# A change to a kernel

A Trainium2 kernel in raw Bass. Each change is traced through the code before it is run; then its result is given, and at the end why.

## The inputs

From the reference program:

~~~python
kernel_name = 'mk_gps_d2_gnn_r16_07cff4'
~~~

The reference program's inputs, by name, type and shape:

~~~text
x: float32 [3125, 256]
src: int32 [50000]
dst: int32 [50000]
L0_gnn_weight: float32 [256, 256]
L0_gnn_attn_l: float32 [4, 64]
L0_gnn_attn_r: float32 [4, 64]
L0_mix_w_qkv: float32 [768, 256, 5]
L0_mix_bn_gamma: float32 [768]
L0_mix_bn_beta: float32 [768]
L0_mix_w_dw: float32 [768, 1, 5]
L0_mix_w_pw: float32 [768, 32, 1]
L0_mix_w_res: float32 [256, 512, 1]
L0_mix_b_res: float32 [256]
L0_ffn_W_gat: float32 [256, 16]
L0_ffn_att_src: float32 [4, 4]
L0_ffn_att_dst: float32 [4, 4]
L0_ffn_b_gat: float32 [16]
L0_ffn_ln_gamma: float32 [16]
L0_ffn_ln_beta: float32 [16]
L0_ffn_W1: float32 [4, 256, 512]
L0_ffn_b1: float32 [4, 512]
L0_ffn_W2: float32 [4, 512, 256]
L0_ffn_b2: float32 [4, 256]
L0_ffn_edge_index: int32 [2, 65536]
L1_gnn_W_w: float32 [256, 256]
L1_gnn_W_b: float32 [256]
L1_gnn_a: float32 [256]
L1_mix_Wq: float32 [256, 256]
L1_mix_bq: float32 [256]
L1_mix_Wk: float32 [256, 256]
L1_mix_bk: float32 [256]
L1_mix_Wv: float32 [256, 256]
L1_mix_bv: float32 [256]
L1_mix_Wo: float32 [256, 256]
L1_mix_bo: float32 [256]
L1_mix_W1: float32 [256, 1024]
L1_mix_b1: float32 [1024]
L1_mix_W2: float32 [1024, 256]
L1_mix_b2: float32 [256]
L1_mix_ln1_g: float32 [256]
L1_mix_ln1_b: float32 [256]
L1_mix_ln2_g: float32 [256]
L1_mix_ln2_b: float32 [256]
L1_ffn_Wr: float32 [256, 8]
L1_ffn_W1s: float32 [256, 1024]
L1_ffn_b1s: float32 [1024]
L1_ffn_W2s: float32 [1024, 256]
L1_ffn_b2s: float32 [256]
L1_ffn_W1p: float32 [8, 256, 1024]
L1_ffn_b1p: float32 [8, 1024]
L1_ffn_W2p: float32 [8, 1024, 256]
L1_ffn_b2p: float32 [8, 256]
~~~

## The kernel

This version passes the check below. Parts that the changes do not touch are left out, as marked.

~~~python
import math
import numpy as np
import concourse.bass as bass
from concourse import mybir
from contextlib import ExitStack
FP32 = mybir.dt.float32
FP16 = mybir.dt.float16
BF16 = mybir.dt.bfloat16
I32 = mybir.dt.int32
ALU = mybir.AluOpType
ACT = mybir.ActivationFunctionType
AX = mybir.AxisListType
N = 3125
P = 125
NT = N // P
D = 256
K2 = D // 128
CH = 4 * P
NCH = N // CH
BIG = 1e30
# ... lines 21 to 24 left out
KB = 32
COLS0 = 512
COLS1 = 400
BC = 16
# ... lines 29 to 37 left out
    def sb(self, name, shape, dt=FP32):
        return self.scope.enter_context(self.nc.sbuf_tensor(name, shape, dt))
# ... lines 40 to 54 left out
class Arena:
    def __init__(self, all_, size):
        self.all, self.size, self.used = all_, size, 0
    def take(self, name, shape, dt=FP32):
        words = -(-math.prod(shape[1:]) * (4 if dt in (FP32, I32) else 2) // 4)
        lo = self.used
        self.used += words
        assert self.used <= self.size, name
        piece = self.all[:shape[0], lo:lo + words]
        if dt is not FP32:
            piece = piece.bitcast(dt)
        return piece if len(shape) == 2 else piece.rearrange("p (a b) -> p a b", a=shape[1])
class Loads:
    def __init__(self, m, name):
        self.sem, self.all = m.sem(name), 0
# ... lines 70 to 94 left out
    m.X = m.sb("X", [P, NT * D])
    m.ident = m.sb("ident", [128, 128])
    m.ps = [m.keep.enter_context(nc.psum_tensor(f"bank{i}", [128, 512], FP32)) for i in range(8)]
# ... lines 98 to 114 left out
    turned, moved = m.sem(tag + "_turned"), m.sem(tag + "_moved")
    xt = m.XT[:, :].rearrange("p (k n) -> p k n", k=K2)
# ... lines 117 to 168 left out
        self.loads, self.stored = Loads(m, tag + "_loaded"), Loads(m, tag + "_stored")
        self.w_ready, self.made, self.kept = m.sem(tag + "_w_ready"), m.sem(tag + "_made"), m.sem(tag + "_kept")
# ... lines 171 to 189 left out
        st = m.sb(tag + "_stats", [P, NT * 6])
        mean, var, tmp, rstd = (m.sb(tag + x, [P, NT]) for x in ("_mean", "_var", "_tmp", "_rstd"))
# ... lines 192 to 214 left out
            def root(act):
                act.wait_ge(var_ready, 1)
                act.sqrt(var[:, :], var[:, :]).then_inc(std_ready, 1)
            turn_tiles(m, block, tag, normed, root, product)
class Gnn0Nodes(NodeProduct):
    H, C = 4, 64
# ... lines 221 to 226 left out
        self.table = m.sb("g0_table", [P, NT * self.ROW])
# ... lines 228 to 233 left out
        m, H = self.m, self.H
# ... lines 235 to 242 left out
        w, att, prod, H = self.w, self.att, self.prod, self.H
# ... lines 244 to 256 left out
    H, C = 4, 64
    def __init__(self, m):
        H, C = self.H, self.C
# ... lines 260 to 266 left out
        self.loads, self.rows = Loads(m, "g0_idx_loaded"), Loads(m, "g0_rows")
# ... lines 268 to 279 left out
    def logits(self, dve):
        e, tot = self.e, self.tot
        dve.wait_ge(self.rows.sem, 16 * 2 * NT)
        dve.tensor_tensor(e[:, :, :], self.al[:, :, :], self.near[:, :, D:], ALU.add)
        dve.drain()
        dve.scalar_tensor_tensor(e[:, :, :], e[:, :, :], 0.01, e[:, :, :], ALU.mult, ALU.max)
        dve.drain()
        dve.tensor_reduce(tot[:, :], e[:, :, :], AX.X, ALU.max)
        dve.drain()
        wide = tot[:, :].unsqueeze(2).broadcast_to((P, NT, self.H))
        dve.tensor_tensor(e[:, :, :], e[:, :, :], wide, ALU.subtract).then_inc(self.e_ready, 1)
# ... lines 291 to 293 left out
    def sums(self, dve):
        m, H, C, e, tot, near, mix = self.m, self.H, self.C, self.e, self.tot, self.near, self.mix
        wide = tot[:, :].unsqueeze(2).broadcast_to((P, NT, H))
        dve.wait_ge(self.e_exp, 1)
        dve.tensor_reduce(tot[:, :], e[:, :, :], AX.X, ALU.add)
        dve.drain()
        dve.reciprocal(tot[:, :], tot[:, :])
        dve.drain()
        dve.tensor_tensor(e[:, :, :], e[:, :, :], wide, ALU.mult)
        dve.drain()
        heads = near[:, :, 0:D].rearrange("p t (h c) -> p t h c", h=H)
        for t in range(NT):
            dve.tensor_tensor(heads[:, t], heads[:, t],
                              e[:, t, :].unsqueeze(2).broadcast_to((P, H, C)), ALU.mult)
        dve.drain()
        dve.tensor_reduce(mix[:, :, :], near[:, :, 0:D].rearrange("p t (h c) -> p t c h", h=H), AX.X, ALU.add)
        dve.drain()
        x4 = m.X[:, :].rearrange("p (t h c) -> p t h c", t=NT, h=H)
        for h in range(H):
            dve.tensor_tensor(x4[:, :, h, :], x4[:, :, h, :], mix[:, :, :], ALU.add)
# ... lines 314 to 318 left out
        ss_ready, root, ratio, logged, scaled = (m.sem("lg_" + x) for x in ("ss_ready", "root", "ratio", "logged", "scaled"))
# ... lines 320 to 372 left out
OC = 6
def mix0_qkv(m, edges):
    nc, io = m.nc, m.io
    wq = m.sb("q0_w", [128, K2, OC * 128])
    gb = m.sb("q0_gb", [128, 2, OC])
    st = m.sb("q0_st", [128, OC, (NCH + 1) * 6])
    mv = m.sb("q0_mv", [128, OC, 2])
    sc = m.sb("q0_sc", [128, OC])
    sh = m.sb("q0_sh", [128, OC])
    loads = Loads(m, "q0_loaded")
    made, copied, var_ready, std_ready, affine = (
        m.sem("q0_" + x) for x in ("made", "copied", "var_ready", "std_ready", "affine"))
# ... lines 385 to 452 left out
def mix0_attention(m, routes):
    nc, io = m.nc, m.io
    G = 4
    U = OC * 128
    Z = 2 * U
    GR = Z // 96
# ... lines 459 to 461 left out
    ks = m.sb("a0_ks", [P, G * GR])
# ... lines 463 to 473 left out
    s1, s2, s3, s4, s5, s6 = (m.sb(f"a0_s{i}", [P, G]) for i in range(6))
    loads = Loads(m, "a0_loaded")
# ... lines 476 to 668 left out
    last = dve.scalar_tensor_tensor(r, q, -float(cols), pos, ALU.mult, ALU.add)
# ... lines 670 to 707 left out
        self.cols, self.nb = cols, cols // BC
# ... lines 709 to 712 left out
        self.H = H
# ... lines 714 to 733 left out
        halves = self.tmp[:, :].bitcast(BF16)
        self.hi = [halves[:, i * 1024:i * 1024 + 512].rearrange("p (t b) -> p t b", b=KB) for i in range(2)]
        self.lo = [halves[:, i * 1024 + 512:(i + 1) * 1024].rearrange("p (t b) -> p t b", b=KB) for i in range(2)]
# ... lines 737 to 742 left out
        self.loads = Loads(m, tag + "_in")
# ... lines 744 to 757 left out
    def wide(x):
        return x.rearrange("p c (e two) -> p c e two", two=2)
# ... lines 760 to 850 left out
        before = self.H3[:, at(t, BC), :]
# ... lines 852 to 895 left out
        diff, sums = self.q, self.r
# ... lines 897 to 916 left out
        m, nb = self.m, self.nb
# ... lines 918 to 959 left out
        bank = self.m.ps[g]
# ... lines 961 to 1035 left out
def nodes_of(table, lo=0):
# ... lines 1037 to 1039 left out
        self.H = H
        self.ke = m.sb(tag + "_ke", [128, ed.cols, H])
        self.cont = m.sb(tag + "_cont", [128, ed.cols])
        self.pen = m.sb(tag + "_pen", [128, ed.cols + 1])
        self.lo = m.sb(tag + "_lo", [P, NT])
        self.hi = m.sb(tag + "_hi", [P, NT])
        self.has = m.sb(tag + "_has", [P, NT])
class SpreadLogits:
    def __init__(self, m, tag, ed, sp_, table, logits):
        H, cols = sp_.H, ed.cols
        self.m, self.ed, self.sp_, self.table, self.logits = m, ed, sp_, table, logits
# ... lines 1051 to 1057 left out
        self.loads, self.rows, self.back = (Loads(m, tag + x) for x in ("_bounds_loaded", "_rows_placed", "_raw_loaded"))
# ... lines 1059 to 1082 left out
    def positions(self, dve):
        sp_, ed, cols, first, dst = self.sp_, self.ed, self.ed.cols, self.first, self.dst
        E = 128 * cols
# ... lines 1086 to 1104 left out
    def spread(self, dve):
        sp_ = self.sp_
        dve.wait_ge(self.back.sem, 16)
        dve.wait_ge(self.own_sem, 16)
        dve.tensor_copy(self.raw[:, 0, :], self.own[:, :])
        dve.drain()
        for h in range(sp_.H):
            dve.tensor_tensor_scan(sp_.ke[:, :, h], sp_.cont[:, :], self.raw[:, :, h], 0.0, ALU.mult, ALU.add)
def spread_logits(m, tag, ed, sp_, table, logits, beside=lambda block: None):
# ... lines 1114 to 1129 left out
def carry_rows(m, tag, ed, H, F, last, table, beside=None):
    nc, cols = m.nc, ed.cols
    W = H * F + 2 * H
# ... lines 1133 to 1142 left out
        dg_ready, wide, a_ready, expd, wt_ready, turned, back, summed, row_ready, stored = (
            m.sem(tag + x) for x in ("_dg_ready", "_wide", "_a_ready", "_expd", "_wt_ready", "_turned",
                                     "_back", "_summed", "_row_ready", "_stored"))
# ... lines 1146 to 1209 left out
def merge_nodes(m, tag, ed, sp_, H, F, result, carry, agg, den, own_e=None, own_f=None):
    nc, cols = m.nc, ed.cols
    HF = H * F
    W = HF + 2 * H
    GT = 5
# ... lines 1215 to 1223 left out
        use = m.sb(tag + "_use", [P, GT])
# ... lines 1225 to 1311 left out
class GatNodes(NodeProduct):
    H, F = 4, 4
    def __init__(self, m, hg):
        super().__init__(m, "gn", self.H * self.F + 2 * self.H)
        HF, H = self.H * self.F, self.H
# ... lines 1317 to 1322 left out
        io, HF = self.m.io, self.H * self.F
# ... lines 1324 to 1335 left out
        w, H, HF = self.w, self.H, self.H * self.F
# ... lines 1337 to 1348 left out
def gat_edges(m, ed, ex, near, arena, next_edges, next_lists):
    nc, io = m.nc, m.io
    H, F, cols = 4, 4, ed.cols
    HF, W = H * F, H * F + 2 * H
    nb = cols // BC
    m.agg0 = m.sb("agg0", [P, NT, HF])
    with Stage(m):
        last = m.sb("ge_last", [128, W])
        G = near[:, :].rearrange("p (t f) -> p t f", f=HF + H)
        spread = Spread(m, "ge", ed, H)
# ... lines 1359 to 1419 left out
        with Stage(m):
# ... lines 1421 to 1423 left out
            with nc.Block() as block:
                @block.vector
                def _(dve):
# ... lines 1427 to 1435 left out
                    wide = spread.cont[:, :].unsqueeze(2).broadcast_to((128, cols, H))
# ... lines 1437 to 1498 left out
def gates0(m):
    nc, io = m.nc, m.io
    H, E, C = 4, 4, 16
    m.gate0 = m.sb("gate0", [P, NT, E])
    with Stage(m):
        par = m.sb("gt_par", [P, 3, C])
        st = m.sb("gt_st", [P, NT, 6])
        mean, var, tmp = (m.sb("gt_" + x, [P, NT]) for x in ("mean", "var", "tmp"))
# ... lines 1507 to 1511 left out
        loads, low_ready, var_ready, std_ready, s_ready, s_exp = (
            Loads(m, "gt_loaded"), *(m.sem("gt_" + x) for x in ("low_ready", "var_ready", "std_ready", "s_ready", "s_exp")))
        with nc.Block() as block:
# ... lines 1515 to 1526 left out
            def _(dve):
# ... lines 1528 to 1555 left out
                wide = tmp[:, :].unsqueeze(2).broadcast_to((P, NT, E))
# ... lines 1557 to 1573 left out
        FC, self.ring = F // 128, ring
        place = place or m.sb
        self.w1 = [place(f"{tag}_w1_{i}", [128, K2, F]) for i in range(ring)]
        self.w2 = [place(f"{tag}_w2_{i}", [128, FC, D]) for i in range(ring)]
        self.b1 = [place(f"{tag}_b1_{i}", [128, FC]) for i in range(ring)]
# ... lines 1579 to 1588 left out
class Experts0:
    E, FC = 4, 4
# ... lines 1591 to 1593 left out
        self.hT = arena.take("x0_hT", [128, self.FC, CH])
        self.place = [near[:P, 0:NT * D], arena.all[:P, 0:NT * D], arena.all[:P, NT * D:2 * NT * D], m.XN]
        self.y_dram = [m.dram(f"x0_y{e}", [P, NT * D]) for e in range(self.E)]
        self.up, self.acted, self.down, self.kept, self.stored, self.freed = (
            m.sem("x0_" + x) for x in ("up", "acted", "down", "kept", "stored", "freed"))
# ... lines 1599 to 1603 left out
    def store(self, sp):
        for e in range(self.E):
            for c in range(NCH + 1):
                lo, hi = c * 4 * D, min((c + 1) * 4, NT) * D
# ... lines 1608 to 1615 left out
        m, w, FC = self.m, self.w, self.FC
# ... lines 1617 to 1632 left out
    def scalar(self, act, e):
        m, w, FC = self.m, self.w, self.FC
        if e == 0:
            act.sem_inc(self.acted, 4)
        def body(c, nt):
            for f in range(FC):
                act.wait_ge(self.up, c * FC + (e * (NCH + 1) * FC + f + 1))
                act.activation(self.hT[:, f, 0:nt * P], m.ps[f % 4][:, 0:nt * P], ACT.Gelu,
                               bias=w.b1[e][:, f:f + 1]).then_inc(self.acted, 1)
# ... lines 1642 to 1665 left out
def experts(m, tag, w, gates, F, load=None, first=0, lo=0, hi=NCH + 1, beside=None, after_tile=None):
    nc = m.nc
    FC = F // 128
    full = min(hi, NCH)
    per_expert = 4 * (full - lo) + (hi - full)
    with Stage(m):
        hT = m.sb(tag + "_hT", [128, FC, CH])
        y = [m.sb(f"{tag}_y{i}", [P, D]) for i in range(2)]
        landed = {}
        up, acted, down, added, read = (m.sem(f"{tag}_{x}") for x in ("up", "acted", "down", "added", "read"))
# ... lines 1676 to 1680 left out
        with nc.Block() as block:
# ... lines 1682 to 1716 left out
            def _(act):
                act.sem_inc(acted, 4)
                for e in range(len(gates)):
                    i = (first + e) % w.ring
                    def body(c, nt):
                        act.wait_ge(read, e * per_expert + c * 4 + 1)
                        for f in range(FC):
                            act.wait_ge(up, (e * (hi - lo) + c) * FC + f + 1)
                            act.activation(hT[:, f, 0:nt * P], m.ps[f % 4][:, 0:nt * P], ACT.Gelu,
                                           bias=w.b1[i][:, f:f + 1]).then_inc(acted, 1)
# ... lines 1727 to 1749 left out
FF = 1024
SHARED_FIRST = 3
TS = 256
# ... lines 1753 to 1771 left out
        count, before, pos, pick = (m.sb(tag + x, [128, NT, E]) for x in ("_count", "_before", "_pos", "_pick"))
# ... lines 1773 to 1845 left out
def routed_experts(m, r, packed, F):
    nc, tag, TL = m.nc, r.tag, r.tiles
    FC, S = F // 128, TS // 128
    O2, OB1, OB2 = K2 * F, K2 * F + FC * D, K2 * F + FC * D + FC
    assert TL % 2 == 0
    with Stage(m):
        w = [m.sb(f"{tag}_w{i}", [128, OB2 + D]) for i in range(2)]
        w1 = [x[:, 0:O2].rearrange("p (k f) -> p k f", k=K2) for x in w]
# ... lines 1854 to 1856 left out
        hT = [m.sb(f"{tag}_hT{i}", [128, FC, TS]) for i in range(2)]
# ... lines 1858 to 1860 left out
        turned, x_ready, up, acted, down, y_read, y_made = (
            m.sem(f"{tag}_{x}") for x in ("turned", "x_ready", "up", "acted", "down", "y_read", "y_made"))
# ... lines 1863 to 1868 left out
        with nc.Block() as block:
# ... lines 1870 to 1893 left out
            def _(pe):
                def turn(i, j):
                    pe.wait_ge(x_loaded[j], (i - j) * 8 + 16)
                    for k in range(K2):
                        for s in range(S):
                            c = (k * S + s) * 128
                            last = pe.transpose(m.ps[6][:, c:c + 128], xs[j][:, s, k * 128:(k + 1) * 128], m.ident[:, :])
                    last.then_inc(turned, 1)
# ... lines 1902 to 1922 left out
            def _(act):
                act.sem_inc(acted, 4)
                def body(i, j, follows, follow2):
                    act.wait_ge(y_read, i * S + 1)
                    for f in range(FC):
                        act.wait_ge(up, i * FC + f + 1)
                        act.activation(hT[j][:, f, :], m.ps[f % 4][:, 0:TS], ACT.Gelu,
                                       bias=w[j][:, OB1 + f:OB1 + f + 1]).then_inc(acted, 1)
                all_tiles(act, body)
            @block.vector
            def _(dve):
# ... lines 1934 to 1940 left out
                def body(i, j, follows, follow2):
# ... lines 1942 to 1944 left out
                    for s in range(S):
                        dve.wait_ge(down, i * S + s + 1)
# ... lines 1947 to 1950 left out
class Combine:
    R = 8
    def __init__(self, m, r):
        self.m, self.r = m, r
        self.near = [m.sb(f"{r.tag}_near{j}", [P, 2, D]) for j in range(self.R)]
        self.rows = [m.sem(f"{r.tag}_rows{j}") for j in range(self.R)]
        self.free = m.sem(r.tag + "_free")
    def gather(self, pool):
        for t in range(NT):
            if t >= self.R:
                pool.wait_ge(self.free, t - self.R + 1)
            for i in range(2):
                pool.indirect_dma_start(out=self.near[t % self.R][:, i, :], out_offset=None, in_=self.r.y,
                                        in_offset=bass.IndirectOffsetOnAxis(ap=self.r.slot[:, i, t:t + 1], axis=0)
                                        ).then_inc(self.rows[t % self.R], 16)
# ... lines 1966 to 1979 left out
class Gnn1Nodes(NodeProduct):
    H, F = 2, 128
# ... lines 1982 to 1986 left out
        self.bias = m.sb("h1_bias", [128, self.ROW])
# ... lines 1988 to 1999 left out
    def store(self, sp):
# ... lines 2001 to 2006 left out
        sp.wait_ge(self.stored.sem, self.stored.all)
        for i in range(4):
            sp.wait_ge(self.row_stored[i], 16 * len(range(i, NT, 4)))
    def prepare(self, dve):
        w, bias, att, prod, H = self.w, self.bias, self.att, self.prod, self.H
# ... lines 2012 to 2017 left out
        for i in range(2):
            lo = D + H * i
# ... lines 2020 to 2029 left out
    def after(self, dve):
        dve.sem_inc(self.kept, 4)
        def body(t, j):
            dve.wait_ge(self.made, t + 1)
# ... lines 2034 to 2040 left out
def gnn1_edges_mix1(m, ed):
    nc, io = m.nc, m.io
    H, F, cols = 2, 128, ed.cols
    HF, W = D, D + 2 * H
    with Stage(m):
        spread = Spread(m, "he", ed, H)
        result = m.dram("he_result", [128 * cols, W])
        carry = m.dram("he_carry", [128, W + 1])
        last = m.sb("he_last", [128, W])
# ... lines 2050 to 2057 left out
        with nc.Block() as block:
            @block.sync
            def _(sp):
                sp.dma_start(own[:, :, :], m.wh_dram.rearrange("(t p) c -> p t c", p=P)[:, :, 0:HF]).then_inc(own_loaded, 16)
            @block.vector
            def _(dve):
# ... lines 2064 to 2070 left out
                for t in range(NT):
                    for h in range(H):
                        lo = t * D + h * F
                        x = m.X[:, lo:lo + F]
                        dve.scalar_tensor_tensor(x, agg[:, t, h * F:(h + 1) * F], den[:, t, h:h + 1], x, ALU.mult, ALU.add)
                dve.wait_ge(own_loaded, 16)
                dve.drain()
                for t in range(NT):
                    x = m.X[:, t * D:(t + 1) * D]
# ... lines 2080 to 2085 stand in the diff
        self.w1 = m.sb("m1_w1", [128, K2, FF])
        self.w2 = m.sb("m1_w2", [128, FF // 128, D])
        self.bq, self.nbq, self.g1, self.s1 = (m.sb("m1_" + x, [128, K2]) for x in ("bq", "nbq", "g1", "s1"))
        self.b1 = m.sb("m1_b1", [128, FF // 128])
        self.rows = m.sb("m1_rows", [1, 2, D])
# ... lines 2091 to 2097 stand in the diff
        self.k_low = [small.take(f"m1_klow{i}", [P, D]) for i in range(2)]
        self.kp = [small.take(f"m1_kp{i}", [P, D]) for i in range(2)]
        self.v1 = [small.take(f"m1_v1{i}", [P, K2, 129]) for i in range(2)]
        self.bmask = small.take("m1_bmask", [128, 128])
        self.loads_kv, self.loads = Loads(m, "m1_kv_loaded"), Loads(m, "m1_loaded")
        self.made, self.kv_in, self.kv_used, self.kx, self.klow, self.kexp, self.mask_ready, self.kv_ready = (
            m.sem("m1_" + x) for x in ("made", "kv_in", "kv_used", "kx", "klow", "kexp", "mask_ready", "kv_ready"))
# ... lines 2105 to 2130 left out
    def keys_tensor(self, pe):
        m = self.m
        pe.wait_ge(self.loads_kv.sem, self.loads_kv.all)
        for k in range(K2):
            pe.matmul(m.ps[4 + k][:, 0:129], m.zero16[:, 0:128], m.zero16[:, 0:129], start=True, stop=False)
        def keys(t):
            if t >= 2:
                pe.wait_ge(self.kx, t - 1)
            for half, w in ((0, self.wk), (1, self.wv)):
                for k in range(K2):
                    last = pe.matmul(m.ps[t % 2][:P, half * D:(half + 1) * D], m.XT[:, k * N + t * P:k * N + (t + 1) * P],
                                     w[:, k, :], start=k == 0, stop=k == K2 - 1)
            last.then_inc(self.made, 1)
        def outer(t):
            j = t % 2
            pe.wait_ge(self.kv_in, t + 1)
            for k in range(K2):
                last = pe.matmul(m.ps[4 + k][:, 0:129], self.kp[j][:, k * 128:(k + 1) * 128], self.v1[j][:, k, :],
                                 start=False, stop=t == NT - 1)
            last.then_inc(self.kv_used, 1)
        keys(0)
        for t in range(NT):
            if t + 1 < NT:
                keys(t + 1)
            outer(t)
    def keys_scalar(self, act):
        for t in range(NT):
            act.wait_ge(self.klow, t + 1)
            act.activation(self.k_low[t % 2][:, :], self.k_low[t % 2][:, :], ACT.Exp).then_inc(self.kexp, 1)
    def keys_vector(self, dve, between):
        m, bkv = self.m, self.bkv
        dve.wait_ge(self.loads_kv.sem, self.loads_kv.all)
        for j in range(2):
            dve.memset(self.v1[j][:, :, 128:129], 1.0)
        for t in range(NT):
            j = t % 2
            dve.wait_ge(self.made, t + 1)
            if t >= 2:
                dve.wait_ge(self.kv_used, t - 1)
            dve.tensor_tensor(self.k_raw[j][:, :], m.ps[j][:P, 0:D], bkv[:, 0, :], ALU.add)
            dve.tensor_tensor(self.v1[j][:, :, 0:128], m.ps[j][:P, D:2 * D].rearrange("p (k c) -> p k c", k=K2),
                              bkv[:, 1, :].rearrange("p (k c) -> p k c", k=K2), ALU.add)
            dve.drain().then_inc(self.kx, 1)
            dve.tensor_scalar(self.k_low[j][:, :], self.k_raw[j][:, :], 0.0, None, ALU.min)
            dve.drain().then_inc(self.klow, 1)
            dve.wait_ge(self.kexp, t + 1)
            dve.scalar_tensor_tensor(self.kp[j][:, :], self.k_raw[j][:, :], 0.0, self.k_low[j][:, :], ALU.max, ALU.add)
            dve.drain().then_inc(self.kv_in, 1)
            if t == 8:
                between(dve)
        dve.wait_ge(self.kv_used, NT)
        dve.wait_ge(self.mask_ready, 1)
        for k in range(K2):
            dve.tensor_tensor(self.kv[:, k, :], m.ps[4 + k][:, 0:128], self.bmask[:, :], ALU.mult)
            dve.tensor_scalar(self.ks[:, k, :], self.bmask[:, :], m.ps[4 + k][:, 128:129], None, ALU.mult)
        dve.wait_ge(self.loads.sem, self.loads.all)
        dve.tensor_scalar(self.nbq[:, :], self.bq[:, :], -1.0, None, ALU.mult)
        dve.drain().then_inc(self.kv_ready, 1)
def sums_and_mix1(m, ed, spread, result, last):
    nc = m.nc
# ... lines 2191 to 2220 stand in the diff
                def gather(t):
                    j = t % R
                    if t >= R:
                        pool.wait_ge(stored[j], 16 * (t // R))
                    for c in range(BC):
                        pool.indirect_dma_start(out=buf[j][:, c, 0:HF + H], out_offset=None, in_=m.wh_dram,
# ... lines 2227 to 2235 left out
            def _(sp):
# ... lines 2237 to 2239 left out
                edges.sync(sp)
                for t in range(nb):
                    sp.wait_ge(summed, t + 1)
                    sp.dma_start(result.rearrange("(p t) w -> p t w", p=128)[:, t * BC:(t + 1) * BC, :], buf[t % R][:, :, :]
                                 ).then_inc(stored[t % R], 16)
                for j in range(R):
# ... lines 2246 to 2373 stand in the diff
                    mx = v[:, :, HF + H:]
                    lo, hi = t * BC, (t + 1) * BC
                    dve.wait_ge(rows[j], 16 * BC * (t // R + 1))
                    dve.tensor_tensor(g, v[:, :, HF:HF + H], spread.ke[:, lo:hi, :], ALU.add)
                    dve.drain()
                    dve.scalar_tensor_tensor(g, g, 0.2, g, ALU.mult, ALU.max)
                    dve.drain()
                    for h in range(H):
                        dve.tensor_tensor_scan(mx[:, :, h], spread.pen[:, lo:hi], g[:, :, h], top[:, h:h + 1], ALU.add, ALU.max)
                    dve.drain()
                    for h in range(H):
                        back = mx[:, ::-1, h]
                        dve.tensor_tensor_scan(back, spread.pen[:, lo + 1:hi + 1][:, ::-1], back, -BIG, ALU.add, ALU.max)
                    dve.drain()
                    dve.tensor_tensor(g, g, mx, ALU.subtract)
                    dve.tensor_tensor(e[j][:, BC, :], top[:, :], mx[:, 0, :], ALU.subtract)
                    dve.drain()
# ... lines 2391 to 2397 stand in the diff
                    dve.wait_ge(e_exp, t + 1)
                    dve.tensor_scalar(first, first, spread.cont[:, lo:lo + 1], None, ALU.mult)
                    dve.drain()
                    dve.tensor_tensor(last[:, HF:HF + H], last[:, HF:HF + H], first, ALU.mult)
                    dve.drain()
                    for h in range(H):
                        dve.tensor_tensor_scan(v[:, :, HF + h], spread.cont[:, lo:hi], e[j][:, 0:BC, h],
                                               last[:, HF + h:HF + h + 1], ALU.mult, ALU.add)
                    dve.wait_ge(weighted, t * BC + 1)
# ... lines 2407 to 2490 stand in the diff
    E = 8
    with Stage(m):
        wr = m.sb("r1_wr", [128, K2, E])
        s = m.sb("r1_s", [P, NT, E])
        tmp = m.sb("r1_tmp", [P, NT])
# ... lines 2496 to 2499 left out
        loads = Loads(m, "r1_loaded")
        low_ready, made, s_ready, s_exp = (m.sem("r1_" + x) for x in ("low_ready", "made", "s_ready", "s_exp"))
        with nc.Block() as block:
# ... lines 2503 to 2514 left out
            def _(pe):
                pe.wait_ge(loads.sem, 16)
                def body(t, j):
# ... lines 2518 to 2520 left out
                    x.then_inc(made, 1)
                tiles_written_out(NT, 1, body)
            @block.vector
            def _(dve):
                wide = tmp[:, :].unsqueeze(2).broadcast_to((P, NT, E))
                dve.wait_ge(made, NT)
# ... lines 2527 to 2552 left out
def store(m):
    out_stored = m.sem("out_stored")
    with m.nc.Block() as block:
        @block.sync
        def _(sp):
            sp.dma_start(m.io["out"].rearrange("(t p) d -> p t d", p=P),
                         m.X[:, :].rearrange("p (t d) -> p t d", d=D)).then_inc(out_stored, 16)
            sp.wait_ge(out_stored, 16)
def program(nc, io, stop=99):
    m = Net(nc, io)
    with m.keep:
# ... lines 2564 to 2599 left out
        if stop >= 5:
            layer_norm(m, "ln3")
            with Stage(m):
# ... lines 2603 to 2611 left out
                def beside(pool):
                    scatter_nodes(m, routes, pool, placed.sem)
                    pool.wait_ge(placed.sem, placed.all)
# ... lines 2615 to 2618 left out
                    experts(m, "xt", w, [None], FF, lo=SHARED_FIRST, beside=combine.gather, after_tile=combine.add)
        store(m)
def columns(v, cols, pad):
# ... lines 2622 to 2628 left out
def pack_experts(W1, b1, W2, b2):
    E, _, F = W1.shape
# ... lines 2631 to 2655 left out
def kernel(**inputs):
# ... lines 2657 to 2660 left out
    io = {k: nc.dram_tensor("in_" + k, a.shape, mybir.dt.from_np(a.dtype), kind="ExternalInput").ap()
          for k, a in arrays.items()}
    io["out"] = nc.dram_tensor("out", (N, D), FP32, kind="ExternalOutput").ap()
# ... lines 2664 to 2666 left out
~~~

## The check

Each version is built for the chip and then run in the instruction-level simulator with its race detector on. The run must end, and the outputs must be finite and agree with the reference within bounds. A version can fail by a data race, a semaphore race, a deadlock, NaN or inf, wrong values, a read of memory that it has not written, or a refusal by the build. The simulator fills memory that was never written with NaN and refuses most reads of bytes that still belong to an earlier tile.

## Change 1, to the kernel above

~~~diff
--- before.py
+++ after.py
@@ -2080,6 +2080,7 @@
                     dve.scalar_tensor_tensor(x, own[:, t, :], none[:, t:t + 1], x, ALU.mult, ALU.add)
 class Mix1:
     HD = 32
+    WORDS = 3720
     def __init__(self, m, hT):
         self.m = m
         self.wq, self.wo = (m.sb("m1_w" + x, [128, K2, D]) for x in "qo")
@@ -2091,7 +2092,7 @@
         self.norm2 = m.sb("m1_norm2", [P, 2, D])
         self.kv = m.sb("m1_kv", [128, K2, 128])
         self.ks = m.sb("m1_ks", [128, K2, 128])
-        small = Arena(hT, (FF // 128) * CH)
+        small = Arena(hT, self.WORDS)
         self.wk, self.wv = (small.take("m1_w" + x, [128, K2, D]) for x in "kv")
         self.bkv = small.take("m1_bkv", [P, 2, D])
         self.k_raw = [small.take(f"m1_kraw{i}", [P, D]) for i in range(2)]
@@ -2191,30 +2192,35 @@
     H, F, cols = 2, 128, ed.cols
     HF, W = D, D + 2 * H
     FC = FF // 128
+    CT = 2
+    CW = CT * P
     nb = cols // BC
     R = 4
-    assert nb == NCH * R + 1
+    LAST = NT // CT
+    assert nb == NT
     with Stage(m):
-        hT_all = m.sb("m1_hT", [128, FC * CH])
-        hT = hT_all[:, :].rearrange("p (f c) -> p f c", f=FC)
-        x = Mix1(m, hT_all)
+        room = m.sb("m1_room", [128, Mix1.WORDS])
+        hT = room[:, 0:FC * CW].rearrange("p (f c) -> p f c", f=FC)
+        qr, ql, oT = (room[:, (FC + i * K2) * CW:(FC + (i + 1) * K2) * CW].rearrange("p (k c) -> p k c", k=K2) for i in range(3))
+        x = Mix1(m, room)
         edges = SpreadLogits(m, "hs", ed, spread, m.s_dram, m.s_logits)
         buf = [m.sb(f"he_buf{i}", [128, BC, W]) for i in range(R)]
         e = [m.sb(f"he_e{i}", [128, BC + 1, H]) for i in range(R)]
         top = m.sb("he_top", [128, H])
-        qr, ql, oT = hT[:, 0:K2, :], hT[:, K2:2 * K2, :], hT[:, 2 * K2:3 * K2, :]
         xt = m.XT[:, :].rearrange("p (k n) -> p k n", k=K2)
-        yT = lambda c, w: xt[:, :, c * CH:c * CH + w]
-        y = m.sb("m1_y", [P, 4, D])
-        st = m.sb("m1_st", [P, 4, 6])
-        mv = m.sb("m1_mv", [P, 4, 2])
-        rs = m.sb("m1_rs", [P, 2, 4])
+        tiles_of = lambda c: CT if c < LAST else 1
+        width = lambda c: tiles_of(c) * P
+        yT = lambda c: xt[:, :, c * CW:c * CW + width(c)]
+        y1, y2 = (m.sb(f"m1_y{i}", [P, CT, D]) for i in (1, 2))
+        st, mv, rs = ([m.sb(f"m1_{n}{i}", [P, CT] + d) for i in range(2)] for n, d in (("st", [6]), ("mv", [2]), ("rs", [])))
         rows, stored = ([m.sem(f"he_{k}{i}") for i in range(R)] for k in ("rows", "stored"))
         e_ready, e_exp, weighted, summed = (m.sem("he_" + k) for k in ("e_ready", "e_exp", "weighted", "summed"))
-        names = ("q_made", "q_phi", "o_made", "o_ready", "o_made2", "var1", "std1",
-                 "y_ready", "y_turned", "y_moved", "up", "acted", "f_made", "var2", "std2")
+        names = ("q_made", "q_phi", "o_made", "o_ready", "o_made2", "var0", "std0",
+                 "y_ready", "y_turned", "y_moved", "up", "acted", "f_made", "var1", "std1")
         S = {k: m.sem("m2_" + k) for k in names}
-        tiles_of = lambda c: 4 if c < NCH else 1
+        halves = lambda bank, w: bank.rearrange("p (k c) -> p k c", k=2)[:, :, 0:w]
+        two = lambda bank, w, size=CW: halves(bank[:, 0:2 * size], w)
+        out_of = lambda bank, j: bank[:P, j * D:(j + 1) * D]
         with nc.Block() as block:
             @block.gpsimd
             def _(pool):
@@ -2246,128 +2252,129 @@
                     sp.wait_ge(stored[j], 16 * len(range(j, nb, R)))
             @block.tensor
             def _(pe):
-                x.keys_tensor(pe)
-                pe.wait_ge(x.loads.sem, x.loads.all)
-                for c in range(NCH + 1):
-                    nt = tiles_of(c)
-                    w = nt * P
+                def queries(c):
                     for o in range(K2):
                         for k in range(K2):
-                            last_q = pe.matmul(m.ps[o][:, 0:w], x.wq[:, k, o * 128:(o + 1) * 128], yT(c, w)[:, k, :],
-                                               start=k == 0, stop=k == K2 - 1)
-                    last_q.then_inc(S["q_made"], 1)
-                    if c == 0:
-                        pe.wait_ge(x.kv_ready, 1)
+                            done = pe.matmul(two(m.ps[0], width(c))[:, o, :], x.wq[:, k, o * 128:(o + 1) * 128], yT(c)[:, k, :],
+                                             start=k == 0, stop=k == K2 - 1)
+                    done.then_inc(S["q_made"], 1)
+                def values(c):
+                    w = width(c)
                     pe.wait_ge(S["q_phi"], c + 1)
-                    for o in range(K2):
-                        pe.matmul(m.ps[2 + o][:, 0:w], x.kv[:, o, :], qr[:, o, 0:w], start=True, stop=False)
-                        pe.matmul(m.ps[2 + o][:, 0:w], x.kv[:, o, :], ql[:, o, 0:w], start=False, stop=True)
-                        pe.matmul(m.ps[o][:, 0:w], x.ks[:, o, :], qr[:, o, 0:w], start=True, stop=False)
-                        done = pe.matmul(m.ps[o][:, 0:w], x.ks[:, o, :], ql[:, o, 0:w], start=False, stop=True)
+                    for bank, table in ((m.ps[2], x.kv), (m.ps[1], x.ks)):
+                        for o in range(K2):
+                            pe.matmul(two(bank, w)[:, o, :], table[:, o, :], qr[:, o, 0:w], start=True, stop=False)
+                            done = pe.matmul(two(bank, w)[:, o, :], table[:, o, :], ql[:, o, 0:w], start=False, stop=True)
                     done.then_inc(S["o_made"], 1)
+                def output(c):
                     pe.wait_ge(S["o_ready"], c + 1)
-                    for j in range(nt):
-                        t = c * 4 + j
-                        out = m.ps[4 + j][:P, 0:D]
+                    for j in range(tiles_of(c)):
+                        t, out = c * CT + j, out_of(m.ps[6], j)
                         pe.matmul(out, m.ones[0:1, 0:P], x.rows[:, 0, :], start=True, stop=False)
                         pe.matmul(out, m.ident[:P, :P], m.XN[:, t * D:(t + 1) * D], start=False, stop=False)
                         for k in range(K2):
                             done = pe.matmul(out, oT[:, k, j * P:(j + 1) * P], x.wo[:, k, :], start=False, stop=k == K2 - 1)
                     done.then_inc(S["o_made2"], 1)
+                def turn(c):
                     pe.wait_ge(S["y_ready"], c + 1)
                     for k in range(K2):
-                        for j in range(nt):
-                            done = pe.transpose(m.ps[k][:, j * P:(j + 1) * P], y[:, j, k * 128:(k + 1) * 128], m.ident[:P, :P])
+                        for j in range(tiles_of(c)):
+                            done = pe.transpose(two(m.ps[3], width(c))[:, k, j * P:(j + 1) * P], y1[:, j, k * 128:(k + 1) * 128],
+                                                m.ident[:P, :P])
                     done.then_inc(S["y_turned"], 1)
+                def up(c):
                     pe.wait_ge(S["y_moved"], c + 1)
                     for f in range(FC):
-                        if c or f >= 4:
-                            pe.wait_ge(S["acted"], c * FC + f - 3)
+                        if f % 2 == 0 and (c or f >= 4):
+                            pe.wait_ge(S["acted"], c * FC + f - 2)
                         for k in range(K2):
-                            done = pe.matmul(m.ps[f % 4][:, 0:w], x.w1[:, k, f * 128:(f + 1) * 128], yT(c, w)[:, k, :],
-                                             start=k == 0, stop=k == K2 - 1)
+                            done = pe.matmul(two(m.ps[4 + f // 2 % 2], width(c))[:, f % 2, :], x.w1[:, k, f * 128:(f + 1) * 128],
+                                             yT(c)[:, k, :], start=k == 0, stop=k == K2 - 1)
                         done.then_inc(S["up"], 1)
+                def down(c):
                     pe.wait_ge(S["acted"], c * FC + FC)
-                    for j in range(nt):
-                        out = m.ps[4 + j][:P, 0:D]
+                    for j in range(tiles_of(c)):
+                        out = out_of(m.ps[7], j)
                         pe.matmul(out, m.ones[0:1, 0:P], x.rows[:, 1, :], start=True, stop=False)
                         for k in range(K2):
-                            pe.matmul(out[:, k * 128:(k + 1) * 128], yT(c, w)[:, k, j * P:(j + 1) * P], m.ident[:, :],
+                            pe.matmul(out[:, k * 128:(k + 1) * 128], yT(c)[:, k, j * P:(j + 1) * P], m.ident[:, :],
                                       start=False, stop=False)
                         for f in range(FC):
                             done = pe.matmul(out, hT[:, f, j * P:(j + 1) * P], x.w2[:, f, :], start=False, stop=f == FC - 1)
-                        done.then_inc(S["f_made"], 1)
+                    done.then_inc(S["f_made"], 1)
+                x.keys_tensor(pe)
+                pe.wait_ge(x.loads.sem, x.loads.all)
+                queries(0)
+                pe.wait_ge(x.kv_ready, 1)
+                for c in range(LAST + 1):
+                    values(c)
+                    output(c)
+                    if c:
+                        up(c - 1)
+                        down(c - 1)
+                    if c < LAST:
+                        queries(c + 1)
+                    turn(c)
+                up(LAST)
+                down(LAST)
             @block.scalar
             def _(act):
-                x.keys_scalar(act)
-                def weights(t):
+                def weigh(t):
                     j = t % R
                     act.wait_ge(e_ready, t + 1)
                     act.activation(e[j][:, :, :], e[j][:, :, :], ACT.Exp)
                     act.drain().then_inc(e_exp, 1)
-                def weigh(t, columns):
-                    j = t % R
-                    for c in columns:
+                    for c in range(BC):
                         for h in range(H):
                             f = buf[j][:, c, h * F:(h + 1) * F]
                             done = act.activation(f, f, ACT.Copy, scale=e[j][:, c, h:h + 1])
                         done.then_inc(weighted, 1)
-                def hidden(c, w, fs):
-                    for f in fs:
-                        act.wait_ge(S["up"], c * FC + f + 1)
-                        act.activation(hT[:, f, 0:w], m.ps[f % 4][:, 0:w], ACT.Relu, bias=x.b1[:, f:f + 1]
-                                       ).then_inc(S["acted"], 1)
-                def queries(c, w):
+                def queries(c):
+                    w = width(c)
                     act.wait_ge(S["q_made"], c + 1)
                     for o in range(K2):
-                        act.activation(ql[:, o, 0:w], m.ps[o][:, 0:w], ACT.Relu, bias=x.nbq[:, o:o + 1], scale=-1.0)
+                        act.activation(ql[:, o, 0:w], two(m.ps[0], w)[:, o, :], ACT.Relu, bias=x.nbq[:, o:o + 1], scale=-1.0)
                     for o in range(K2):
-                        act.activation(qr[:, o, 0:w], m.ps[o][:, 0:w], ACT.Relu, bias=x.bq[:, o:o + 1])
+                        act.activation(qr[:, o, 0:w], two(m.ps[0], w)[:, o, :], ACT.Relu, bias=x.bq[:, o:o + 1])
                     act.drain()
                     act.activation(ql[:, :, 0:w], ql[:, :, 0:w], ACT.Exp, scale=-1.0).then_inc(S["q_phi"], 1)
-                def turned(c, w):
+                def hidden(c):
+                    w = width(c)
                     act.wait_ge(S["y_turned"], c + 1)
                     for k in range(K2):
-                        act.activation(yT(c, w)[:, k, :], m.ps[k][:, 0:w], ACT.Identity, bias=x.s1[:, k:k + 1],
+                        act.activation(yT(c)[:, k, :], two(m.ps[3], w)[:, k, :], ACT.Identity, bias=x.s1[:, k:k + 1],
                                        scale=x.g1[:, k:k + 1])
                     act.drain().then_inc(S["y_moved"], 1)
+                    for f in range(FC):
+                        act.wait_ge(S["up"], c * FC + f + 1)
+                        act.activation(hT[:, f, 0:w], two(m.ps[4 + f // 2 % 2], w)[:, f % 2, :], ACT.Relu,
+                                       bias=x.b1[:, f:f + 1]).then_inc(S["acted"], 1)
+                def root(c, i):
+                    nt = tiles_of(c)
+                    act.wait_ge(S[f"var{i}"], c + 1)
+                    act.sqrt(rs[i][:, 0:nt], rs[i][:, 0:nt]).then_inc(S[f"std{i}"], 1)
+                x.keys_scalar(act)
                 act.wait_ge(x.kv_ready, 1)
-                for c in range(NCH + 1):
-                    nt = tiles_of(c)
-                    w, t = nt * P, c * R
-                    queries(c, w)
-                    if c == 0:
-                        weights(0)
-                        weigh(0, range(BC))
-                    if nt == 4:
-                        weights(t + 1)
-                        weigh(t + 1, range(BC))
-                    act.wait_ge(S["var1"], c + 1)
-                    act.sqrt(rs[:, 0, 0:nt], rs[:, 0, 0:nt]).then_inc(S["std1"], 1)
-                    if nt == 4:
-                        weights(t + 2)
-                        weigh(t + 2, range(BC))
-                    turned(c, w)
-                    if nt == 4:
-                        hidden(c, w, range(0, 2))
-                        weights(t + 3)
-                        for i in range(4):
-                            weigh(t + 3, range(4 * i, 4 * i + 4))
-                            if i < 3:
-                                hidden(c, w, range(2 * i + 2, 2 * i + 4))
-                        weights(t + 4)
-                        weigh(t + 4, range(BC))
-                    else:
-                        hidden(c, w, range(FC))
-                    act.wait_ge(S["var2"], c + 1)
-                    act.sqrt(rs[:, 1, 0:nt], rs[:, 1, 0:nt]).then_inc(S["std2"], 1)
+                queries(0)
+                for c in range(LAST):
+                    t = c * CT
+                    if c >= 2:
+                        root(c - 2, 1)
+                    weigh(t)
+                    if c:
+                        hidden(c - 1)
+                    root(c, 0)
+                    weigh(t + 1)
+                    queries(c + 1)
+                root(LAST - 2, 1)
+                hidden(LAST - 1)
+                root(LAST, 0)
+                root(LAST - 1, 1)
+                hidden(LAST)
+                weigh(LAST * CT)
+                root(LAST, 1)
             @block.vector
             def _(dve):
-                dve.memset(last[:, 0:HF + H], 0.0)
-                dve.memset(top[:, :], -BIG)
-                x.keys_vector(dve, edges.positions)
-                edges.spread(dve)
-                dve.drain()
                 def logits(t):
                     j = t % R
                     v, g = buf[j], e[j][:, 0:BC, :]
@@ -2391,7 +2398,7 @@
                     dve.tensor_scalar(e[j][:, BC, :], e[j][:, BC, :], spread.cont[:, lo:lo + 1], None, ALU.mult)
                     dve.tensor_copy(top[:, :], mx[:, BC - 1, :])
                     dve.drain().then_inc(e_ready, 1)
-                def first_sums(t):
+                def sums(t):
                     j = t % R
                     v, first = buf[j], e[j][:, BC, :]
                     lo, hi = t * BC, (t + 1) * BC
@@ -2407,84 +2414,83 @@
                     for h in range(H):
                         f = slice(h * F, (h + 1) * F)
                         dve.scalar_tensor_tensor(v[:, 0, f], last[:, f], e[j][:, BC, h:h + 1], v[:, 0, f], ALU.mult, ALU.add)
-                    dve.drain()
-                    row_sums(t, range(1, BC // 2))
-                def row_sums(t, columns):
-                    v = buf[t % R]
-                    for c in columns:
+                    for c in range(1, BC):
+                        dve.drain()
                         dve.wait_ge(weighted, t * BC + c + 1)
-                        dve.scalar_tensor_tensor(v[:, c, 0:HF], v[:, c - 1, 0:HF], spread.cont[:, t * BC + c:t * BC + c + 1],
+                        dve.scalar_tensor_tensor(v[:, c, 0:HF], v[:, c - 1, 0:HF], spread.cont[:, lo + c:lo + c + 1],
                                                  v[:, c, 0:HF], ALU.mult, ALU.add)
-                        dve.drain()
-                def last_sums(t):
-                    row_sums(t, range(BC // 2, BC))
-                    dve.tensor_copy(last[:, 0:HF + H], buf[t % R][:, BC - 1, 0:HF + H])
+                    dve.drain()
+                    dve.tensor_copy(last[:, 0:HF + H], v[:, BC - 1, 0:HF + H])
                     dve.drain().then_inc(summed, 1)
-                def sums(t):
-                    first_sums(t)
-                    last_sums(t)
-                def normal_sums(c, nt, i):
+                def spread_of(c, i):
+                    nt, bank, made = tiles_of(c), m.ps[6 + i], (S["o_made2"], S["f_made"])[i]
+                    dve.wait_ge(made, c + 1)
                     for j in range(nt):
-                        if i:
-                            dve.wait_ge(S["f_made"], c * 4 + j + 1)
-                        dve.bn_stats(st[:, j, :], m.ps[4 + j][:P, 0:D])
+                        dve.bn_stats(st[i][:, j, :], out_of(bank, j))
                     dve.drain()
                     for j in range(nt):
-                        dve.bn_aggr(mv[:, j, :], st[:, j, :])
-                    dve.drain()
-                    dve.tensor_scalar(rs[:, i, 0:nt], mv[:, 0:nt, 1], 1e-5, None, ALU.add).then_inc(S[f"var{i + 1}"], 1)
-                def normalize(c, nt, i):
-                    dve.wait_ge(S[f"std{i + 1}"], c + 1)
-                    dve.reciprocal(rs[:, i, 0:nt], rs[:, i, 0:nt])
+                        dve.bn_aggr(mv[i][:, j, :], st[i][:, j, :])
+                    dve.drain()
+                    dve.tensor_scalar(rs[i][:, 0:nt], mv[i][:, 0:nt, 1], 1e-5, None, ALU.add).then_inc(S[f"var{i}"], 1)
+                def normalize(c, i, y):
+                    nt = tiles_of(c)
+                    dve.wait_ge(S[f"std{i}"], c + 1)
+                    dve.reciprocal(rs[i][:, 0:nt], rs[i][:, 0:nt])
                     dve.drain()
                     for j in range(nt):
-                        dve.tensor_scalar(y[:, j, :], m.ps[4 + j][:P, 0:D], mv[:, j, 0:1], rs[:, i, j:j + 1],
+                        dve.tensor_scalar(y[:, j, :], out_of(m.ps[6 + i], j), mv[i][:, j, 0:1], rs[i][:, j:j + 1],
                                           ALU.subtract, ALU.mult)
                     return dve.drain()
-                def attention(c, w):
+                def attention(c):
+                    w = width(c)
                     dve.wait_ge(S["o_made"], c + 1)
-                    for o in range(K2):
-                        dve.tensor_scalar(ql[:, o, 0:w], m.ps[o][:, 0:w], 1e-6, None, ALU.add)
+                    dve.tensor_scalar(ql[:, :, 0:w], two(m.ps[1], w), 1e-6, None, ALU.add)
                     dve.drain()
                     dve.reciprocal(ql[:, :, 0:w], ql[:, :, 0:w])
                     dve.drain()
-                    for o in range(K2):
-                        dve.tensor_tensor(oT[:, o, 0:w], m.ps[2 + o][:, 0:w], ql[:, o, 0:w], ALU.mult)
+                    dve.tensor_tensor(oT[:, :, 0:w], two(m.ps[2], w), ql[:, :, 0:w], ALU.mult)
                     dve.drain().then_inc(S["o_ready"], 1)
-                def after_attention(c, nt):
-                    dve.wait_ge(S["o_made2"], c + 1)
-                    normal_sums(c, nt, 0)
-                    normalize(c, nt, 0).then_inc(S["y_ready"], 1)
-                def after_feed_forward(c, nt):
+                def after_attention(c):
+                    normalize(c, 0, y1).then_inc(S["y_ready"], 1)
+                def after_feed_forward(c):
+                    nt = tiles_of(c)
                     wide = lambda i: x.norm2[:, i, :].unsqueeze(1).broadcast_to((P, nt, D))
-                    normal_sums(c, nt, 1)
-                    normalize(c, nt, 1)
-                    dve.tensor_tensor(y[:, 0:nt, :], y[:, 0:nt, :], wide(0), ALU.mult)
-                    dve.drain()
-                    dve.tensor_tensor(y[:, 0:nt, :], y[:, 0:nt, :], wide(1), ALU.add)
-                    dve.drain()
-                    xx = m.X[:, c * 4 * D:(c * 4 + nt) * D]
-                    dve.tensor_tensor(xx, y[:, 0:nt, :].rearrange("p j d -> p (j d)"), xx, ALU.add)
-                    dve.drain()
-                logits(0)
-                for c in range(NCH + 1):
-                    nt = tiles_of(c)
-                    w, t = nt * P, c * R
-                    if nt == 4:
-                        logits(t + 1)
+                    normalize(c, 1, y2)
+                    dve.tensor_tensor(y2[:, 0:nt, :], y2[:, 0:nt, :], wide(0), ALU.mult)
+                    dve.drain()
+                    dve.tensor_tensor(y2[:, 0:nt, :], y2[:, 0:nt, :], wide(1), ALU.add)
+                    dve.drain()
+                    xx = m.X[:, c * CT * D:(c * CT + nt) * D]
+                    dve.tensor_tensor(xx, y2[:, 0:nt, :].rearrange("p j d -> p (j d)"), xx, ALU.add)
+                    dve.drain()
+                dve.memset(last[:, 0:HF + H], 0.0)
+                dve.memset(top[:, :], -BIG)
+                x.keys_vector(dve, edges.positions)
+                edges.spread(dve)
+                dve.drain()
+                for c in range(LAST):
+                    t = c * CT
+                    logits(t)
+                    if c >= 2:
+                        after_feed_forward(c - 2)
+                    attention(c)
                     sums(t)
-                    attention(c, w)
-                    if nt == 4:
-                        logits(t + 2)
-                        first_sums(t + 1)
-                    after_attention(c, nt)
-                    if nt == 4:
-                        last_sums(t + 1)
-                        logits(t + 3)
-                        sums(t + 2)
-                        logits(t + 4)
-                        sums(t + 3)
-                    after_feed_forward(c, nt)
+                    spread_of(c, 0)
+                    logits(t + 1)
+                    after_attention(c)
+                    sums(t + 1)
+                    if c:
+                        spread_of(c - 1, 1)
+                after_feed_forward(LAST - 2)
+                attention(LAST)
+                spread_of(LAST, 0)
+                after_attention(LAST)
+                spread_of(LAST - 1, 1)
+                after_feed_forward(LAST - 1)
+                logits(LAST * CT)
+                sums(LAST * CT)
+                spread_of(LAST, 1)
+                after_feed_forward(LAST)
                 dve.tensor_copy(last[:, HF + H:], top[:, :])
 def gates1(m, load_next):
     nc, io = m.nc, m.io
~~~

### Trace

1. The diff, hunk by hunk:
- `WORDS = 3720`. `Arena(hT, self.WORDS)` replaces a 4000-word arena.
- Chunks shrink: `CT = 2`, `CW = 250`, `LAST = 25 // 2 = 12`, so c runs 0..12. Chunk 12 has one tile and width 125.
- `room` holds `hT`, `qr`, `ql`, `oT`. `y` splits into `y1`, `y2`, and `st`, `mv`, `rs` become one per norm. Semaphores are renamed var0/std0 and var1/std1.
- PE: functions `queries` (bank 0), `values` (banks 2, 1), `output` (6), `turn` (3), `up` (4, 5), `down` (7), in a software pipeline.
- ACT: `weigh`, `queries`, `hidden`, `root`, in a new order.
- DVE: whole `sums`, `spread_of`, `normalize`, and a new order with an epilogue.

2. Arena total, in words: wk and wv 1024, bkv 512, k_raw 512, k_low 512, kp 512, v1 2*258 = 516, bmask 128. The sum is 3716, at most 3720. The views need (8 + 6)*250 = 3500, which also fits. SBUF use goes down (4000 to 3720 words, y 1024 to 2*512).

3. Is room reused too early? `qr`, `ql`, `oT` cover words 2000..3500, over k_raw, k_low, kp and v1. ACT runs `act.wait_ge(x.kv_ready, 1)` before `queries(0)`, and kv_ready follows `kv_used >= NT` and the last bmask reads. `attention(0)` and `hidden(0)` come later still. Ordered.

4. Bank halves and start flags. `two(bank, w)` views columns 0..499 as two halves of 250, so it stays inside 512. By the Trainium skill's PSUM page, a start clears the written bits of the whole bank and quadrants. In `queries`, `values`, `up`, `output` and `down`, each half's group ends before the next half's start, and data survive the clear. No partial sum is lost.

5. Bank 0 after the keys: PE `outer(24)` waits `kv_in >= 25`, which DVE issues after its drained reads of banks 0 and 1. So `queries(0)` is safe. Banks 4 and 5 are read for kv and ks before kv_ready, which PE awaits before the loop. In steady state, `queries(c+1)` writes bank 0 after `values(c)` waited for `q_phi >= c+1`, behind ACT's reads.

6. Buffers `ql` and `qr`: ACT `queries(c+1)` overwrites `ql` after `q_made >= c+2`. PE gives that after `output(c)`, which waited `o_ready >= c+1`, behind DVE's drain. `oT`: `attention(c)` writes it after `o_made >= c+1`, issued by PE after `output(c-1)`; the tensor page says matmuls complete in program order. `hT`: `up(c)` follows `down(c-1)`. `y1`: `spread_of(c, 0)` awaits `output(c)`, after `turn(c-1)`. All are closed.

7. Banks 1, 2, 3, 6. `values(c)` rewrites 1 and 2 after `output(c-1)` waited `o_ready >= c`. `turn(c)` rewrites 3 after `up(c-1)` waited `y_moved >= c`. `output(c)` rewrites 6 after `turn(c-1)` waited `y_ready >= c`, issued after `normalize(c-1, 0)` drained. Ordered.

8. Banks 4 and 5. In `up(0)`, f = 0 writes half 0 of bank 4 and increments `up` to 1. f = 1 has no acted wait, since the test is `f % 2 == 0`, and writes half 1 of bank 4. ACT in `hidden(0)` passes `up >= 0 + 0 + 1` and reads half 0 of bank 4. What keeps the PE write of half 1 away from the ACT read of half 0? Nothing. The PSUM page counts a TensorE write against a ScalarE read in one bank and quadrant as a collision even on disjoint columns. Byte ranges do not overlap here, so whether it is reported depends on how the detector treats banks. In the removed code each f had its own bank among four, and f was waited on individually.
The reuse count itself holds: f = 4 waits acted >= 2, so f = 0 and 1 were read. At c = 1, f = 0 waits acted >= 6, so 4 and 5 of chunk 0 (bank 4) were read.

9. Bank 7 in steady state. DVE reads it in `spread_of(c-1, 1)` at the end of trip c, and again in `normalize(c-1, 1, y2)` in trip c+1, before `attention(c+1)`. PE `down(c)` runs in trip c+1 after `output(c+1)`, which waits `o_ready >= c+2` from that attention. For c = 5: `after_feed_forward(4)`, then `attention(6)` and o_ready 7, then `output(6)`, then `down(5)`. Safe.

10. Bank 7 at the end. For `down(11)`: the epilogue has `after_feed_forward(10)`, then `attention(12)` giving o_ready 13, then `output(12)`, then `down(11)`. Safe.
For `down(12)`, PE has only these waits after that: `turn(12)` on y_ready 13, `up(12)` on y_moved 13 and acted, `down(12)` on acted >= 104. DVE issues y_ready 13 in `after_attention(LAST)`, which stands before `spread_of(LAST - 1, 1)` and `after_feed_forward(LAST - 1)`. ACT runs `root(LAST - 1, 1)` (var1 >= 12, then std1 becomes 12), then `hidden(LAST)`, which waits only on y_turned 13 and up.
So var1 = 12 orders the bn_stats reads before `down(12)`. DVE's second read, `dve.tensor_scalar(y[:, j, :], out_of(m.ps[6 + i], j), ...)` for chunk 11, comes after std1 = 12 and signals nobody. `down(12)` writes `out_of(m.ps[7], 0)`, columns 0..255, exactly the columns read for j = 0.

11. Could something unlisted order that pair? DVE's next increment after `after_feed_forward(11)` is e_ready 25 in `logits(24)`, which ACT awaits only in `weigh(24)`, after `hidden(12)`. PE waits for nothing later. The pair is unordered on overlapping bytes. In timing, eight `up` steps separate them, so values may come out right, but no wait closes it.

12. Deadlock. c = 0: `logits(0)` and `weigh(0)`; `attention(0)` needs `values(0)`, which needs q_phi 1. `spread_of(0,0)` needs `output(0)`; var0 1 lets `root(0,0)` run; y_ready 1 frees `turn(0)`. c = 2: `root(0,1)` needs var1 1 from the end of DVE trip 1, which needs `down(0)`; PE reaches it after `output(1)`, fed by `hidden(0)`. In the epilogue, `hidden(11)` precedes `root(12,0)`, and PE `up(11)` needs only `attention(12)`. No cycle. Twenty-five weigh and sums calls match nb = 25.

13. Weighing: space, counts and liveness hold. The certain fault is bank 7, `down(12)` against `normalize(11, 1)`, unordered on the same columns. Earlier in time, the shared banks 4 and 5 let PE write while ACT reads the other half, a possible bank conflict. Both are unordered accesses, so the forecast is a data race.

Verdict before the run: it fails with a data race (chance of passing: 6 in 100).

### Result

The version failed with a data race.

~~~text
PsumBankConflict: PSUM bank conflict (core 0): Activation READ(bank4) and the earlier PE WRITE(bank4) both use PSUM bank 4, partitions 0-31, and nothing orders them: the earlier instruction is PE instruction #8475 and engine Activation is only synchronized with PE instructions through #8473.
Prior Instruction I-14155 :  PE Matmult out=[dt.float32@bank4_set+250:[[512, 128], [1, 250]]] in=[dt.float32@XT_set+3125:[[6250, 128], [1, 250]], dt.float32@m1_w1_set+1152:[[2048, 128], [1, 128]]] start_tensor_calc=False stop_tensor_calc=True tile_size=(128, 128) tile_position=(0, 0)  update:S[m2_up]++1
Current Instruction I-15185 : ACT Activation wait:S[m2_up]>=1 out=[dt.float32@m1_room_set:[[3720, 128], [1, 250]]] in=[dt.float32@bank4_set:[[512, 128], [1, 250]], dt.float32@m1_b1_set:[[8, 128], [1, 1]], 1, 0] func=ActivationFunctionType.Relu  update:S[m2_acted]++1
~~~

## Trying a fix

Step 8 found the reported fault: PE's f = 1 matmul (I-14155, `bank4_set+250`) is unordered with Activation I-15185, which waits `m2_up` >= 1; one count must cover both writers. Steps 10 and 11 found a second fault: `down(12)` is unordered with `normalize(11, 1)` on bank 7. The last `y_ready` should follow those reads.

~~~diff
--- before.py
+++ after.py
@@ -2347,5 +2347,5 @@
                     act.drain().then_inc(S["y_moved"], 1)
                     for f in range(FC):
-                        act.wait_ge(S["up"], c * FC + f + 1)
+                        act.wait_ge(S["up"], c * FC + f // 2 * 2 + 2)
                         act.activation(hT[:, f, 0:w], two(m.ps[4 + f // 2 % 2], w)[:, f % 2, :], ACT.Relu,
                                        bias=x.b1[:, f:f + 1]).then_inc(S["acted"], 1)
@@ -2485,7 +2485,7 @@
                 attention(LAST)
                 spread_of(LAST, 0)
-                after_attention(LAST)
                 spread_of(LAST - 1, 1)
                 after_feed_forward(LAST - 1)
+                after_attention(LAST)
                 logits(LAST * CT)
                 sums(LAST * CT)
~~~

Each pair in bank 4 or 5 is now complete before Activation reads it, and the unchanged `acted` wait at even f guards its reuse. The last `y_ready` now follows the chunk 11 reads, so `turn(12)` holds back `down(12)`. The deadlock risk is small: PE reaches `down(11)` before `turn(12)`, `var0` is already signalled for `root(12, 0)`, and `root(11, 1)` precedes `hidden(12)`. A fault in the left-out lines or in the bank views remains possible. Chance of passing: 88 in 100.

The patched version passed the check.

The run confirms that the two hunks together pass; it tests neither alone, and the patched version was not run on a chip. In the code they cure both faults. The moved `after_attention(LAST)` gives up an overlap: `turn(12)` now also waits for chunk 11's `y2` scaling and its addition into `m.X`, though only the `normalize(11, 1)` reads matter. A semaphore incremented by that drain and awaited in `down` would order just those.

## Why change 1 failed

The deciding rule is that engines are kept apart by PSUM bank and quadrant, not by address. The Trainium skill's PSUM page states it, and measured a TensorE write against a ScalarE read colliding even at disjoint columns, with an error status and mostly wrong data in the reader. Before the change each f-block had a bank of its own among four, so a wait for one block covered every write that could meet its read. A chip would be harmed whenever the two accesses overlap (not run); the back-to-back f = 1 matmuls make that likely.

The trace in hindsight. Step 8 decided it. Its doubt, "depends on how the detector treats banks", is settled: the detector goes by bank.

Step 13 is false in "The certain fault is bank 7" beside "a possible bank conflict": bank 4 is unordered on every schedule too and is met first, at c = 0.

Step 12 is false in "`up(11)` needs only `attention(12)`": it also waits `y_moved` >= 12 and `acted` values. `hidden(11)` supplies the former, `hidden(10)` and `hidden(11)` the latter, so no cycle follows.

Steps 10 and 11 name a second fault that holds in the code but that no run shows. The patched version lacks it: the last `y_ready`, which `turn(12)` awaits ahead of `down(12)`, now follows the bank 7 reads of chunk 11.

To carry over. When outputs that had a PSUM bank each are packed two to a bank on the same quadrants, and another engine reads them, check that the reader's wait covers the last write of the pair to those quadrants of the bank, not just the write to its own half, and that the reuse wait covers the last read.
